# A change to a kernel

A Trainium2 kernel in raw Bass. Each change is traced through the code before it is run; then its result is given, and at the end why.

## The inputs

The reference program's inputs, by name, type and shape:

~~~text
L0_attn_x: float32 [1, 2048, 256]
L0_attn_Wq: float32 [256, 256]
L0_attn_bq: float32 [256]
L0_attn_Wk: float32 [256, 64]
L0_attn_bk: float32 [64]
L0_attn_Wv: float32 [256, 64]
L0_attn_bv: float32 [64]
L0_attn_Wo: float32 [256, 256]
L0_attn_bo: float32 [256]
L0_ffn_gate_w: float32 [64, 256]
L0_ffn_experts_w1: float32 [64, 176, 256]
L0_ffn_experts_w2: float32 [64, 256, 176]
L0_ffn_shared_gate_up: float32 [704, 256]
L0_ffn_shared_down: float32 [256, 352]
~~~

## The kernel

This version passes the check below. Parts that the changes do not touch are left out, as marked.

~~~python
import concourse.bass as bass
from concourse import mybir
from contextlib import ExitStack
import numpy as np
T, H = 2048, 256
NH, NKV, HD = 16, 4, 16
E, I, K = 64, 176, 6
SI = 2 * I
P = 128
NT = T // P
QB = 512
NB = T // QB
J = NH // NKV
HI = I // 2
CH = H // P
UNITS = NB * NKV
NFILL = 8
MROWS = 3
NBLK = 160
SLOTS = NBLK * P
STEP = 8
ROWS = T * K
RW = H + 1
EPS = 1e-5
TWO_ONES = float(np.array([0x3F803F80], np.uint32).view(np.float32)[0])
BIG = -1.0e30
def preln_attention_moe(nc, x, w_qkv, b_q, b_k, b_v, b_o, w_o, gate, w_sh1, w_sh2, w1, w2, trig, cst, out):
    f32, bf16, i32, u32 = mybir.dt.float32, mybir.dt.bfloat16, mybir.dt.int32, mybir.dt.uint32
    ALU, ACT, AX = mybir.AluOpType, mybir.ActivationFunctionType, mybir.AxisListType
    ds = bass.ds
    q_d = nc.dram_tensor("rotated_q", [NB, J, NKV, HD, QB], bf16).ap()
    k_d = nc.dram_tensor("rotated_k", [NB, NKV, HD, QB], bf16).ap()
    xs_d = nc.dram_tensor("slot_rows", [SLOTS, RW], f32).ap()
    y_d = nc.dram_tensor("expert_rows", [ROWS, H], f32).ap()
    ctx = ExitStack()
    with ctx:
        def sb(name, shape, dt=f32):
            return ctx.enter_context(nc.sbuf_tensor(name, shape, dt))
        def sem(name):
            return ctx.enter_context(nc.semaphore(name))
        x_sb = sb("x_sb", [P, NT * H])
# ... lines 42 to 44 left out
        wo = sb("wo", [P, NKV, H])
        gate_sb = sb("gate_sb", [P, CH, E])
# ... lines 47 to 58 left out
        ident16 = sb("ident16", [P, P], bf16)
        kmask16 = sb("kmask16", [P, P], bf16)
        stats = sb("stats", [P, NT, 6])
        mv = sb("mv", [P, NT * 2])
        rstd = sb("rstd", [P, NT])
        rs_tmp = sb("rs_tmp", [P, 2, NT])
        xn = sb("xn", [P, 4, H])
        xnT = sb("xnT", [P, CH, QB])
        q_aug = sb("q_aug", [P, UNITS, QB], bf16)
        k_pad = sb("k_pad", [P, J, NKV * T], bf16)
        v_all = sb("v_all", [P, NKV * NT * 32])
        v_cur = sb("v_cur", [P, NT, 32])
        p_ring = sb("p_ring", [P, 8, QB])
        o_nrm = sb("o_nrm", [P, UNITS * QB])
        cos, sin = o_nrm[:, 0:T], o_nrm[:, T:2 * T]
        rot = o_nrm[:, 2 * T:4 * T].bitcast(bf16).rearrange("p (a t) -> p a t", a=4)
        xn2T = sb("xn2T", [P, CH, T])
        m_part = sb("m_part", [P, 16, NB])
        m_row, m_neg, m_r1, m_r2 = sb("m_row", [P, 16]), sb("m_neg", [P, 16]), sb("m_r1", [P, 16]), sb("m_r2", [P, 16])
# ... lines 78 to 83 left out
        places = {"k_pad": [k_pad[:, :, :].rearrange("p a b -> p (a b)").bitcast(f32), 0, J * NKV * T // 2],
                  "o_nrm": [o_nrm[:, :], 0, UNITS * QB],
                  "p_ring": [p_ring[:, :, :].rearrange("p a b -> p (a b)"), 0, 8 * QB],
                  "q_aug": [q_aug[:, :, :].rearrange("p a b -> p (a b)").bitcast(f32), 0, UNITS * QB // 2]}
        def lt(n, dt=f32, rows=P, where="k_pad"):
            ap, at, size = places[where]
            places[where][1] += n
            assert at + n <= size, where
            return ap[0:rows, at:at + n] if dt == f32 else ap[0:rows, at:at + n].bitcast(dt)
        hs = lt(4 * QB, rows=HI).rearrange("p (m t) -> p m t", m=4)
        hot = lt(NT * K * E // 2, bf16)
        hot_v = hot.rearrange("p (n k e) -> p n k e", n=NT, k=K)
        cum, spare, ones_row = lt(T, rows=E), lt(T), lt(T, rows=E)
        hotT = spare[0:E, :]
        stage = [lt(K * RW, where="o_nrm").rearrange("p (k w) -> p k w", k=K) for _ in range(2)]
        xn2_all = p_ring[:, :, :].rearrange("p a b -> p (a b)")
        lg = [xn_flat[:, h * 8 * E:(h + 1) * 8 * E] for h in range(2)]
        ex = [xnT[:, h, :] for h in range(2)]
        pr = lt(8 * E)
        row8, sum8, sum6 = [lt(8) for _ in range(2)], lt(8), lt(8)
        top8, idx8, idxf = lt(64), lt(64, u32), lt(64)
        wts = lt(NT * K)
        slot, slot_i = lt(NT * K), lt(NT * K, i32)
        row_i, row_f = lt(NT * K, i32), lt(NT * K)
        cnt = lt(8, rows=E)
        past_end = lt(NBLK, rows=E)
        eob = lt(NBLK, i32, rows=1)
        sg = lt(2 * QB, rows=HI).rearrange("p (a t) -> p a t", a=2)
        w1s = [lt(CH * I, where="q_aug").rearrange("p (c i) -> p c i", c=CH) for _ in range(4)]
        w2s = [lt(2 * H, rows=HI, where="q_aug").rearrange("p (c n) -> p c n", c=2) for _ in range(4)]
        ids_y = [lt(1, i32) for _ in range(STEP)]
        xg, ys = [lt(RW, where="o_nrm") for _ in range(STEP)], [spare[:, n * H:(n + 1) * H] for n in range(STEP)]
        xgT = [lt(H, where="o_nrm") for _ in range(2)]
        hT = [lt(2 * P, rows=HI, where="o_nrm") for _ in range(2)]
        prod = o_nrm[:, UNITS * QB - NT * K * E // 2:]
        yk = [o_nrm[:, n * K * H:(n + 1) * K * H] for n in range(4)]
        acc = [o_nrm[:, 4 * K * H + n * H:4 * K * H + (n + 1) * H] for n in range(4)]
        bank = [ctx.enter_context(nc.psum_tensor(f"bank{n}", [P, 512], f32)) for n in range(8)]
        bank16 = [b[:, :].bitcast(bf16) for b in bank]
        S_Q = bank[0:4]
        S_K = bank[4:6]
        C_BANKS = [bank[n] for n in (0, 1, 6, 7)]
        PV = bank[6]
        passed = sem("passed")
        ld_x = [sem(f"ld_x{n}") for n in range(4)]
        (ld_w, ld_qkv, k_ones, rot_stored, zero_set, ld_c, ld_late, consts16, q_zeroed, k_zeroed,
         v_ones, dve, pool) = map(sem, (
            "ld_w", "ld_qkv", "k_ones", "rot_stored", "zero_set", "ld_c", "ld_late", "consts16", "q_zeroed", "k_zeroed",
            "v_ones", "dve_chain", "pool_chain"))
        (xn_ready, xn_used, xnT_ready, q_mm, k_mm, v_mm, rot_terms, rot_done, qk_placed, v_done) = map(sem, (
            "xn_ready", "xn_used", "xnT_ready", "q_mm", "k_mm", "v_mm", "rot_terms", "rot_done",
            "qk_placed", "v_done"))
        (sq_ready, sq_used, sk_ready, p_ready, pv_done, v_staged, max_ready, split_done, mT_ready,
         mrow_placed, o_done, pv_copied, sums_moved, inverted, inv_moved, scale_ready,
         scale_row_set, xb_done) = map(sem, (
            "sq_ready", "sq_used", "sk_ready", "p_ready", "pv_done", "v_staged", "max_ready", "split_done",
            "mT_ready", "mrow_placed", "o_done", "pv_copied", "sums_moved", "inverted",
            "inv_moved", "scale_ready", "scale_row_set", "xb_done"))
        (wo_mm, x1_done, xn2_ready, xn2_used, xn2T_ready, logit_mm, logit_sub,
         exp_done, hot_ready) = map(sem, (
            "wo_mm", "x1_done", "xn2_ready", "xn2_used", "xn2T_ready",
            "logit_mm", "logit_sub", "exp_done", "hot_ready"))
        (hot_mm, hotT_done, late_consts, padded, base_mm, slotT_ready, slotT_mm, past_ready, eob_mm,
         eob_ready, slot_ready, filled, fill_set, staged) = map(sem, (
            "hot_mm", "hotT_done", "late_consts", "padded", "base_mm", "slotT_ready", "slotT_mm",
            "past_ready", "eob_mm", "eob_ready", "slot_ready", "filled", "fill_set", "staged"))
        scattered = [sem(f"scattered{n}") for n in range(2)]
        (sh_mm, sg_ready, hs_ready, shd_mm, sh_added) = map(sem, (
# ... lines 152 to 158 left out
        out_stored = [sem(f"out_stored{n}") for n in range(4)]
        def wait(eng, s, value):
            if not isinstance(value, int) or value > 0:
                eng.wait_ge(s, value)
        def wait_apart(eng, s, value):
            wait(eng, s, value)
            if not isinstance(value, int):
                eng.sem_inc(passed, 1)
        class Chain:
            def __init__(self, eng, s):
                self.eng, self.s, self.base, self.n = eng, s, 0, 0
            def link(self, ins):
                self.n += 1
                ins.then_inc(self.s, 1)
                wait_apart(self.eng, self.s, self.base + self.n)
            def enter(self, step, per):
                self.start, self.per = self.base + self.n, per
                self.base, self.n = step * per + self.start, 0
            def leave(self, steps):
                assert self.n == self.per
                self.base, self.n = self.start + steps * self.per, 0
        def key_tiles(b):
            return 4 * (b + 1)
        def tiles_before(b, g):
            return g * key_tiles(b) + 8 * b * (b + 1)
        def maxes_before(b, g):
            return g * (16 * (b + 1)) + 32 * b * (b + 1)
        def max_chunks(b):
            return [(tt, c, j) for tt in range(4) for c in range(b + 1) for j in range(J)]
        def chunks_beside(b, mb):
            widths = [QB + 256 - P * max(0, st - 4 * b) for st in range(key_tiles(b))]
            costs = [QB + 64 if c < mb else P * (tt + 1) + 64 for tt, c, _ in max_chunks(mb)]
            beside, n, done = [], 0, 0
            for st in range(len(widths)):
                start = n
                while n < len(costs) and (done + costs[n]) * sum(widths) <= sum(widths[:st + 1]) * sum(costs):
                    done += costs[n]
                    n += 1
                beside.append(range(start, n))
            return beside
        def sk_bank(mb, n):
            return S_K[n % 2] if mb is not None else (S_K + S_Q)[n % 4]
# ... lines 201 to 215 left out
        def heads_of(odd):
            return heads2[:, ds(odd * QB, QB)]
        def has_next(mb, mg):
            return mb is not None or mg == 0
        block = ctx.enter_context(nc.Block())
        @block.sync
        def _(sp):
# ... lines 223 to 232 left out
            sp.dma_start(bo[:, :], b_o).then_inc(ld_w, 16)
            sp.dma_start(o_nrm[:, 0:2 * T], trig).then_inc(ld_w, 16)
            sp.dma_start(wo[:, :, :], w_o).then_inc(ld_late, 16)
            sp.dma_start(gate_sb[:, :, :], gate).then_inc(ld_late, 16)
            sp.dma_start(sh1[:, :, :], w_sh1).then_inc(ld_late, 16)
            sp.dma_start(sh2[:, :, :], w_sh2).then_inc(ld_late, 16)
# ... lines 239 to 255 left out
            def sums_out(u, odd):
                wait_apart(sp, pv_copied, u + 1)
                wait(sp, inverted, u)
                for j in range(J):
                    sp.dma_start(sums[32 * j:32 * j + 32, :],
                                 heads2[32 * j + HD:32 * j + HD + 1, ds(odd * QB, QB)].rearrange("p (r c) -> p r c", c=16)).then_inc(sums_moved, 16)
            def inverses_back(u):
                wait_apart(sp, inverted, u + 1)
                wait(sp, scale_ready, u)
                for j in range(J):
                    sp.dma_start(scale_row[32 * j:32 * j + 1, :].rearrange("p (r c) -> p r c", c=16),
                                 inv_sums[32 * j:32 * j + 32, :]).then_inc(inv_moved, 16)
            def body(b, g, mb, mg, odd):
                if not (isinstance(g, int) and b + g == 0):
                    sums_out(g + (4 * b - 1), odd * -1 + 1)
                    inverses_back(g + (4 * b - 1))
# ... lines 272 to 276 left out
            def load_weights(it, s):
                expert = sp.value_load(eob[0:1, ds(it * STEP + s, 1)], min_val=0, max_val=E - 1)
                sp.wait_ge(down_mm, it * STEP + (s + 1))
                sp.dma_start(w1s[s % 4].unsqueeze(1), w1[:, ds(expert, 1), :, :]).then_inc(w_loaded[s % 4], 16)
                sp.dma_start(w2s[s % 4].unsqueeze(1), w2[:, ds(expert, 1), :, :]).then_inc(w_loaded[s % 4], 16)
# ... lines 282 to 292 left out
        def _(gp):
# ... lines 294 to 307 left out
            def stage_v(b, g):
                nst, before = key_tiles(b), tiles_before(b, g)
                for st in range(nst):
                    wait_apart(gp, pv_done, before + (st + 1 - nst))
                    nc.gpsimd.tensor_copy(v_cur[:, nst - 1 - st, :], v_all[:, ds(g * (NT * 32) + st * 32, 32)]).then_inc(v_staged, 1)
            def split(u):
                part = [m_stage[:, :, :].rearrange("p t (j r) -> p t j r", j=J)[:, :, :, r] for r in range(MROWS)]
                neg, r1, r2 = (t[:, :].rearrange("p (t j) -> p t j", t=4) for t in (m_neg, m_r1, m_r2))
                gp.wait_ge(max_ready, u + 1)
                wait_apart(gp, mT_ready, u)
                chain.link(nc.gpsimd.tensor_scalar(m_neg[:, :], m_row[:, :], -1.0, None, ALU.mult))
                chain.link(nc.gpsimd.tensor_copy(part[0], neg))
                chain.link(nc.gpsimd.tensor_tensor(r1, neg, part[0], ALU.subtract))
                chain.link(nc.gpsimd.tensor_copy(part[1], r1))
                chain.link(nc.gpsimd.tensor_tensor(r2, r1, part[1], ALU.subtract))
                nc.gpsimd.tensor_copy(part[2], r2).then_inc(split_done, 1)
            def normalise(u, odd):
                gp.wait_ge(scale_ready, u + 1)
                nc.gpsimd.tensor_tensor(o_nrm[:, ds(u * QB, QB)], heads_of(odd), scale, ALU.mult).then_inc(o_done, 1)
            def body(b, g, mb, mg, odd):
                if has_next(mb, mg):
                    chain.base, chain.n = g * 5 + (split_links + 5 * (4 * b + 1)), 0
                    split(g + (4 * b + 1))
                stage_v(b, g)
                if not (isinstance(g, int) and 4 * b + g < 2) and (mb is not None or mg == 0):
                    normalise(g + (4 * b - 2), odd)
                if mb is None:
                    normalise(g + (4 * b - 1), 1 - odd)
# ... lines 336 to 338 left out
            for n in range(NT):
                nc.gpsimd.tensor_tensor(x_sb[:, n * H:(n + 1) * H], x_sb[:, n * H:(n + 1) * H], bo[:, :], ALU.add
                                        ).then_inc(xb_done, 1)
            split_links = chain.n
            split(0)
# ... lines 344 to 351 left out
            nc.gpsimd.tensor_copy(row_f, row_i).then_inc(late_consts, 1)
            gp.wait_ge(filled, 16 * NFILL)
            gp.wait_ge(slot_ready, 1)
            for n in range(NT):
# ... lines 356 to 361 left out
            def scatter(it, s):
                gp.wait_ge(idy_ready, it * STEP + (s + 1 + STEP))
                wait_apart(gp, y_ready, it * STEP + (s + 3))
                gp.indirect_dma_start(
                    out=y_d[:, :], out_offset=bass.IndirectOffsetOnAxis(ap=ids_y[s].bitcast(u32), axis=0),
                    in_=ys[s], in_offset=None, bounds_check=ROWS - 1, oob_is_err=False).then_inc(y_stored[s], 16)
# ... lines 368 to 371 left out
        def _(act):
            act.wait_ge(zero_set, 1)
            for j in range(J):
                nc.scalar.copy(k_pad[:, j, :].bitcast(f32), zero[:, :].to_broadcast([P, NKV * T // 2])).then_inc(k_zeroed, 1)
            act.sem_inc(xnT_ready, 2)
            with act.Fori(0, NB) as b:
                act.wait_ge(xn_used, b * 4 + 8)
                act.wait_ge(v_mm, b + 1)
                for c in range(CH):
                    nc.scalar.copy(xnT[:, c, :], bank[c][:, :]).then_inc(xnT_ready, 1)
            def place_max_rows(u, j):
                act.wait_ge(mT_ready, u + 1)
                rows = slice(32 * j, 32 * j + MROWS)
                nc.scalar.copy(q_aug[rows, ds(u, 1), :].rearrange("p u t -> p (u t)"), bank16[7][rows, 0:QB]
                               ).then_inc(mrow_placed, 1)
            xs_fill = xs_d.rearrange("(b p) w -> p b w", p=P)
            act.wait_ge(fill_set, 1)
            act.wait_ge(rot_done, NB * 4 + 4)
            def body(b, g, mb, mg, odd):
                before = tiles_before(b, g)
                for st in range(key_tiles(b)):
                    if st == key_tiles(b) // 2:
                        if b >= NB - NFILL // NKV:
                            n = NBLK // NFILL
                            act.dma_start(xs_fill[:, ds(g * n + (b - NB + NFILL // NKV) * (NKV * n), n), :],
                                          fill.unsqueeze(1).to_broadcast([P, n, RW])).then_inc(filled, 16)
                    at = 128 * max(0, st - 4 * b)
                    for j in range(J):
                        chunk = 4 * st + j
                        act.wait_ge(sk_ready, before * 4 + (chunk + 1))
                        if j == 0:
                            wait(act, pv_done, before + (st - 1))
                        nc.scalar.activation(p_ring[:, chunk % 8, at:QB], sk_bank(mb, chunk)[:, at:QB], ACT.Exp).then_inc(p_ready, 1)
                        if st == key_tiles(b) // 2 and has_next(mb, mg):
                            place_max_rows(g + (4 * b + 1), j)
                    if st == 0:
                        copy_heads(before, g + (4 * b - 1), odd * -1 + 1)
            def copy_heads(tiles, u, odd):
                wait(act, pv_done, tiles)
                wait(act, o_done, u - 1)
                if not isinstance(u, int) or u >= 0:
                    nc.scalar.copy(heads_of(odd), PV[:, :]).then_inc(pv_copied, 1)
            for j in range(J):
                place_max_rows(0, j)
            bodies(act, body)
            copy_heads(tiles_before(NB - 1, NKV), UNITS - 1, 1)
            for b in range(NB):
                act.wait_ge(xn2_used, b + 1)
                for c in range(CH):
                    nc.scalar.copy(xn2T[:, c, b * QB:(b + 1) * QB], bank[2 + 2 * (b % 2) + c][:, :]).then_inc(xn2T_ready, 1)
            for h in range(2):
                act.wait_ge(logit_sub, h + 1)
                nc.scalar.activation(ex[h], lg[h], ACT.Exp).then_inc(exp_done, 1)
            for n in range(4):
                act.wait_ge(hot_mm, n + 1)
                nc.scalar.copy(hotT[:, n * QB:(n + 1) * QB], bank[n][0:E, :]).then_inc(hotT_done, 1)
            def stage_tile(b, m):
                if not isinstance(b, int) or 4 * b + m >= 2:
                    act.wait_ge(scattered[m % 2], b * (32 * K) + m // 2 * (16 * K))
                nc.scalar.copy(stage[m % 2][:, :, 0:H], xn2_all[:, ds(b * (4 * H) + m * H, H)].unsqueeze(1).to_broadcast([P, K, H]))
                nc.scalar.copy(stage[m % 2][:, :, H], row_f[:, ds(b * (4 * K) + m * K, K)]).then_inc(staged, 1)
            def gates_and_tiles(b, more):
                for m in range(4):
                    act.wait_ge(sh_mm, b * 4 + (m + 1))
                    act.wait_ge(hs_ready, b * 4 + (m + 1))
                    nc.scalar.activation(sg[:, m % 2, :], bank[m % 2][0:HI, :], ACT.Silu).then_inc(sg_ready, 1)
                    if m == 0:
                        stage_tile(b, 2)
                    if m == 2:
                        stage_tile(b, 3)
                if more:
                    stage_tile(b + 1, 0)
                    stage_tile(b + 1, 1)
            act.wait_ge(late_consts, 2)
            act.wait_ge(xn2_ready, NT)
            stage_tile(0, 0)
            stage_tile(0, 1)
            gates_and_tiles(0, True)
            with act.Fori(1, NB - 1) as b:
                gates_and_tiles(b, True)
# ... lines 452 to 455 left out
            def load_rows(it, s):
                act.wait_ge(idy_ready, it * STEP + (s + 1))
                act.dma_start(xg[s].unsqueeze(1), xs_v[:, ds(it * STEP + s, 1), :]).then_inc(xg_loaded[s], 16)
            def silu(it, s):
                act.wait_ge(up_mm, it * STEP + (s + 3))
                act.wait_ge(down_mm, it * STEP + (s + 3))
                nc.scalar.activation(hT[s % 2], bank[2 + s % 2][0:HI, 0:2 * P], ACT.Silu).then_inc(h_ready, 1)
            def copy_y(it, s):
                act.wait_ge(down_mm, it * STEP + (s + 5))
                wait(act, y_stored[s], it * 16)
                nc.scalar.copy(ys[s], bank[4 + s % 2][:, 0:H]).then_inc(y_ready, 1)
            act.sem_inc(h_ready, 2)
            act.sem_inc(y_ready, 2)
# ... lines 469 to 471 left out
            def silu_and_copy(it):
                for s in range(STEP):
                    silu(it + (s + 1) // STEP, (s + 1) % STEP)
                    load_rows(it + (s + 6) // STEP, (s + 6) % STEP)
                    copy_y(it, s)
# ... lines 477 to 495 left out
        def _(v):
# ... lines 497 to 502 left out
            nc.vector.tensor_copy(kmask16[:, :], kmask).then_inc(consts16, 1)
            def inv_sqrt(n, at=0):
                var, y, y2, half = mv_all[:, at:at + n, 1], rstd[:, at:at + n], rs_tmp[:, 0, 0:n], rs_tmp[:, 1, 0:n]
                link(nc.vector.tensor_scalar(half, var, EPS, None, ALU.add))
                link(nc.vector.tensor_scalar(y2.bitcast(i32), half.bitcast(i32), 1, None, ALU.logical_shift_right))
                nc.vector.tensor_scalar(half, half, 0.5, None, ALU.mult)
                link(nc.vector.tensor_scalar(y.bitcast(i32), y2.bitcast(i32), -1.0, float(0x5F3759DF), ALU.mult, ALU.add))
                for _ in range(3):
                    link(nc.vector.scalar_tensor_tensor(y2, y, -1.0, y, ALU.mult, ALU.mult))
                    link(nc.vector.tensor_tensor(y2, y2, half, ALU.mult))
                    link(nc.vector.scalar_tensor_tensor(y, y2, 1.5, y, ALU.add, ALU.mult))
            mv_all = mv[:, :].rearrange("p (n w) -> p n w", w=2)
            def statistics(tiles):
                for n in tiles:
                    if n % 4 == 0:
                        v.wait_ge(ld_x[n // 4], 16)
                    last = nc.vector.bn_stats(stats[:, n, :], x_sb[:, n * H:(n + 1) * H])
                link(last)
                for n in tiles:
                    last = nc.vector.bn_aggr(mv[:, 2 * n:2 * n + 2], stats[:, n, :])
                link(last)
                inv_sqrt(len(tiles), tiles[0])
            def normalise_rows(b, used):
                wait(v, xn_used, used)
                for tt in range(4):
                    nc.vector.tensor_scalar(xn[:, tt, :], x_sb[:, ds(b * (4 * H) + tt * H, H)], mv[:, ds(b * 8 + 2 * tt, 1)],
                                            rstd[:, ds(b * 4 + tt, 1)], ALU.subtract, ALU.mult).then_inc(xn_ready, 1)
            v_rows = v_all[:, :].rearrange("p (g m) -> p g m", g=NKV)
            def biases_and_rotation(b):
                for part, (mm, rows, even, odd) in enumerate((
                        (q_mm, P, (bank[2], slice(0, P), bq[:, 0:1]), (bank[3], slice(0, P), bq[:, 1:2])),
                        (k_mm, 32, (bank[4], slice(0, 32), bk[0:32, :]), (bank[4], slice(32, 64), bk[32:64, :])))):
                    v.wait_ge(rot_done, b * 4 + (2 * part + 2))
                    v.wait_ge(mm, b + 1)
                    for n, ((src, at, bias), tabl) in enumerate(((even, cos), (odd, sin), (even, sin), (odd, cos))):
                        nc.vector.scalar_tensor_tensor(p_ring[0:rows, 4 * part + n, :], src[at, :], bias,
                                                       tabl[at, ds(b * QB, QB)], ALU.add, ALU.mult).then_inc(rot_terms, 1)
                v.wait_ge(v_mm, b + 2)
                v_ps = bank[6][:, 0:4 * NKV * HD].rearrange("p (n g d) -> p n g d", n=4, g=NKV)
# ... lines 542 to 558 left out
            def row_max(b, g, n):
                tt, c, j = max_chunks(b)[n]
                src = S_Q[n % 4]
                at = m_part[:, tt * J + j, c:c + 1]
                if c < b:
                    v.wait_ge(sq_ready, maxes_before(b, g) + (n + 1))
                    nc.vector.reduce_max(at, src[:, :], AX.X).then_inc(sq_used, 1)
                else:
                    w = 128 * (tt + 1)
                    wait_apart(v, sq_ready, maxes_before(b, g) + (n + 1))
                    nc.vector.tensor_tensor_reduce(out=src[:, 0:w], in0=src[:, 0:w], in1=qmask[:, 512 - w:512], scale=1.0,
                                                   scalar=-3.0e38, op0=ALU.add, op1=ALU.max, accum_out=at).then_inc(sq_used, 1)
            def row_max_all(b, g, u, between=None):
                wait_apart(v, max_ready, u)
                for n in range(16 * (b + 1)):
                    row_max(b, g, n)
                    if between:
                        between(n + 1)
                v.wait_ge(sq_used, maxes_before(b, g) + 16 * (b + 1))
                wait(v, split_done, u)
                nc.vector.reduce_max(m_row[:, :], m_part[:, :, 0:b + 1], AX.X).then_inc(max_ready, 1)
            def invert_sums(u):
                v.wait_ge(sums_moved, (u + 1) * (16 * J))
                nc.vector.reciprocal(inv_sums[:, :], sums[:, :]).then_inc(inverted, 1)
            def spread_scale(u):
                v.wait_ge(inv_moved, (u + 1) * (16 * J))
                wait_apart(v, o_done, u)
                nc.vector.stream_shuffle(scale, scale_row, [0] * 32).then_inc(scale_ready, 1)
            def body(b, g, mb, mg, odd):
                first, u = isinstance(g, int) and b == 0, g + 4 * b
                if mb is None:
                    if mg == 0:
                        spread_scale(u - 2)
                    invert_sums(u - 1)
                    spread_scale(u - 1)
                    return
                def between(n):
                    if n == 6 * (mb + 1) and not (first and g < 2):
                        spread_scale(u - 2)
                row_max_all(mb, mg, u + 2, between)
                if not (first and g < 1):
                    invert_sums(u - 1)
            row_max_all(0, 0, 0)
            row_max_all(0, 1, 1)
            bodies(v, body)
            def residual(n):
                xs = x_sb[:, n * H:(n + 1) * H]
                v.wait_ge(wo_mm, n + 1)
                nc.vector.tensor_tensor(xs, C_BANKS[n % 4][:, 0:H], xs, ALU.add).then_inc(x1_done, 1)
                if n % 8:
                    statistics2(n - 1)
            def statistics2(n):
                v.wait_ge(x1_done, n + 1)
                return nc.vector.bn_stats(stats[:, n, :], x_sb[:, n * H:(n + 1) * H])
            invert_sums(UNITS - 1)
            v.wait_ge(xb_done, NT)
            for n in range(4):
                residual(n)
            spread_scale(UNITS - 1)
            for h in range(2):
                tiles = range(8 * h, 8 * h + 8)
                for n in tiles:
                    if n >= 4:
                        residual(n)
                link(statistics2(8 * h + 7))
                for n in tiles:
                    last = nc.vector.bn_aggr(mv[:, 2 * n:2 * n + 2], stats[:, n, :])
                link(last)
                inv_sqrt(8, 8 * h)
                for n in tiles:
                    nc.vector.tensor_scalar(xn2_all[:, n * H:(n + 1) * H], x_sb[:, n * H:(n + 1) * H], mv[:, 2 * n:2 * n + 1],
                                            rstd[:, n:n + 1], ALU.subtract, ALU.mult).then_inc(xn2_ready, 1)
            def each(t):
                return t.rearrange("p (n e) -> p n e", n=8)
            v.wait_ge(filled, 16 * NFILL)
            for h in range(2):
                v.wait_ge(logit_mm, h + 1)
                logits = each(bank[6 + h][:, :])
                link(nc.vector.reduce_max(row8[h], logits, AX.X))
                nc.vector.tensor_tensor(each(lg[h]), logits, row8[h].unsqueeze(2).to_broadcast([P, 8, E]), ALU.subtract
                                        ).then_inc(logit_sub, 1)
            for h in range(2):
                v.wait_ge(exp_done, h + 1)
                link(nc.vector.reduce_sum(sum8, each(ex[h]), AX.X))
                link(nc.vector.reciprocal(sum8, sum8))
                link(nc.vector.tensor_tensor(each(pr), each(ex[h]), sum8.unsqueeze(2).to_broadcast([P, 8, E]), ALU.mult))
                for t in range(8):
                    last = nc.vector.max(top8[:, 8 * t:8 * t + 8], pr[:, E * t:E * t + E])
                link(last)
                for t in range(8):
                    last = nc.vector.max_index(idx8[:, 8 * t:8 * t + 8], top8[:, 8 * t:8 * t + 8], pr[:, E * t:E * t + E])
                link(last)
                link(nc.vector.reduce_sum(sum6, each(top8)[:, :, 0:K], AX.X))
                link(nc.vector.reciprocal(sum6, sum6))
                link(nc.vector.tensor_tensor(each(wts[:, h * 8 * K:(h + 1) * 8 * K]), each(top8)[:, :, 0:K],
                                             sum6.unsqueeze(2).to_broadcast([P, 8, K]), ALU.mult))
                link(nc.vector.tensor_copy(idxf, idx8))
                nc.vector.tensor_tensor(hot_v[:, 8 * h:8 * h + 8], iota_e.unsqueeze(1).unsqueeze(1).to_broadcast([P, 8, K, E]),
                                        each(idxf)[:, :, 0:K].unsqueeze(3).to_broadcast([P, 8, K, E]), ALU.is_equal
                                        ).then_inc(hot_ready, 1)
            v.wait_ge(hotT_done, 4)
            v.wait_ge(late_consts, 2)
            link(nc.vector.tensor_tensor_scan(cum, ones_row, hotT, 0.0, ALU.mult, ALU.add))
            c_int = cnt.bitcast(i32)
            link(nc.vector.tensor_scalar(c_int[:, 0:1], cum[:, T - 1:T], float(P - 1), None, ALU.add))
            link(nc.vector.tensor_scalar(c_int[:, 1:2], c_int[:, 0:1], -P, None, ALU.bitwise_and))
            nc.vector.tensor_copy(cnt[:, 2:3], c_int[:, 1:2]).then_inc(padded, 1)
            v.wait_ge(base_mm, 1)
            nc.vector.tensor_copy(cnt[:, 4:5], bank[5][0:E, 1:2])
            link(nc.vector.tensor_scalar(cnt[:, 3:4], bank[5][0:E, 0:1], -1.0, None, ALU.add))
            nc.vector.tensor_scalar(past_end, blk_start, cnt[:, 4:5], None, ALU.is_ge).then_inc(past_ready, 1)
            nc.vector.tensor_scalar(cum, cum, cnt[:, 3:4], None, ALU.add).then_inc(slotT_ready, 1)
            prod_v = prod.rearrange("p (n k e) -> p n k e", n=8, k=K)
            for h in range(2):
                v.wait_ge(slotT_mm, h + 1)
                slots = bank[6 + h][:, :].rearrange("p (n e) -> p n e", n=8).unsqueeze(2).to_broadcast([P, 8, K, E])
                link(nc.vector.tensor_tensor(prod_v, hot_v[:, 8 * h:8 * h + 8], slots, ALU.mult))
                link(nc.vector.reduce_sum(slot[:, h * 8 * K:(h + 1) * 8 * K].rearrange("p (n k) -> p n k", k=K), prod_v, AX.X))
            nc.vector.tensor_copy(slot_i, slot).then_inc(slot_ready, 1)
            v.wait_ge(eob_mm, 1)
            link(nc.vector.tensor_scalar(past_end[0:1, :], bank[5][0:1, 2:2 + NBLK], float(E - 1), None, ALU.min))
            nc.vector.tensor_copy(eob, past_end[0:1, :]).then_inc(eob_ready, 1)
            v.sem_inc(hs_ready, 2)
            v.sem_inc(sh_added, 2)
            with v.Fori(0, NB) as b:
                v.wait_ge(shd_mm, b * 4 + 4)
                for m in range(4):
                    v.wait_ge(sg_ready, b * 4 + (m + 1))
                    nc.vector.tensor_tensor(hs[:, m, :], bank[2 + m % 2][0:HI, :], sg[:, m % 2, :], ALU.mult).then_inc(hs_ready, 1)
                for tt in range(4):
                    xs = x_sb[:, ds(b * (4 * H) + tt * H, H)]
                    v.wait_ge(shd_mm, b * 4 + (tt + 5))
                    nc.vector.tensor_tensor(xs, bank[4 + tt % 2][:, 0:H], xs, ALU.add).then_inc(sh_added, 1)
            def rows_T(it, s):
                v.wait_ge(xg_T, it * STEP + (s + 5))
                v.wait_ge(up_mm, it * STEP + (s + 1))
                nc.vector.tensor_copy(xgT[s % 2], bank[s % 2][:, 0:H]).then_inc(xgT_ready, 1)
                wait(v, y_stored[s], it * 16)
                nc.vector.tensor_copy(ids_y[s], xg[s][:, H:RW]).then_inc(idy_ready, 1)
            v.sem_inc(xgT_ready, 2)
            v.sem_inc(idy_ready, STEP)
            def blocks(it):
                for s in range(STEP):
                    rows_T(it, s)
# ... lines 703 to 708 left out
            with v.Fori(0, NT // 4) as it:
                chain.enter(it, 4 * (K - 1))
                for pair in range(2):
                    for k in range(K):
                        for h in (2 * pair, 2 * pair + 1):
# ... lines 714 to 716 left out
                            else:
                                wait_apart(v, dve, chain.base + chain.n - (1 if k < K - 1 or h % 2 == 0 else 0))
                            prev = x_sb[:, ds(it * (4 * H) + h * H, H)] if k == 0 else acc[h]
                            ins = nc.vector.scalar_tensor_tensor(acc[h], yk[h][:, k * H:(k + 1) * H],
# ... lines 721 to 728 left out
        def _(pe):
            def mm(o, lhsT, rhs, first=True, last=True):
                return nc.tensor.matmul(o, lhsT, rhs, start=first, stop=last)
            pe.wait_ge(ld_c, 16)
# ... lines 733 to 735 left out
            def rows_to_T(b):
                for tt in range(4):
                    pe.wait_ge(xn_ready, b * 4 + (tt + 1))
                    for c in range(CH):
                        last = nc.tensor.transpose(bank[c][:, tt * P:(tt + 1) * P], xn[:, tt, c * P:(c + 1) * P], ident)
                    last.then_inc(xn_used, 1)
            def qkv(b):
                pe.wait_ge(xnT_ready, b * 2 + 4)
                cols = ((2, 0, P, None, -4), (3, P, P, q_mm, None), (4, 2 * P, 64, k_mm, 0))
                for bk_n, at, m, done, used in cols:
                    if used is not None:
                        wait(pe, rot_terms, b * 8 + used)
                    for c in range(CH):
                        last = mm(bank[bk_n][0:m, :], wqkv[:, c, at:at + m], xnT[:, c, :], c == 0, c == CH - 1)
# ... lines 750 to 764 left out
            def score_q(b, g, n):
                tt, c, j = max_chunks(b)[n]
                w = QB if c < b else 128 * (tt + 1)
                before = maxes_before(b, g)
                wait(pe, sq_used, before + (n - 3))
                mm(S_Q[n % 4][:, 0:w], q_aug[:, ds(g + 4 * b, 1), tt * P:(tt + 1) * P].rearrange("p u t -> p (u t)"),
                   k_pad[:, j, ds(g * T + c * QB, w)]).then_inc(sq_ready, 1)
            def score_k(b, g, mb, st, j):
                n, before = 4 * st + j, tiles_before(b, g)
                at = 128 * max(0, st - 4 * b)
                diagonal = st >= 4 * b
                wait(pe, p_ready, before * 4 + (n - 1 if mb is not None or n < 2 else n - 3))
                o = sk_bank(mb, n)
                last = mm(o[:, at:QB], k_pad[:, j, ds(g * T + st * P, P)],
                          q_aug[:, ds(g + 4 * b, 1), at:QB].rearrange("p u t -> p (u t)"), True, not diagonal)
                if diagonal:
                    last = mm(o[:, at:at + P], ident16[:, :], kmask16[:, :], False, True)
                last.then_inc(sk_ready, 1)
            def p_times_v(b, g, st, j):
                before = tiles_before(b, g)
                at = 128 * max(0, st - 4 * b)
                pe.wait_ge(p_ready, before * 4 + (4 * st + j + 1))
                if j == 0:
                    pe.wait_ge(v_staged, before + (st + 1))
                    if st == 0:
                        wait(pe, pv_copied, g + 4 * b)
                last = mm(PV[32 * j:32 * j + 32, at:QB], v_cur[:, key_tiles(b) - 1 - st, :], p_ring[:, (4 * st + j) % 8, at:QB],
                          st == 0, False)
                if j == J - 1:
                    last.then_inc(pv_done, 1)
            def last_p_times_v(tiles, j):
                pe.wait_ge(p_ready, tiles * 4 + (j - 3))
                if j == 0:
                    pe.wait_ge(v_staged, tiles)
                last = mm(PV[32 * j:32 * j + 32, QB - P:QB], v_cur[:, 0, :], p_ring[:, 4 + j, QB - P:QB], False, True)
                if j == J - 1:
                    last.then_inc(pv_done, 1)
            def transpose_max(u):
                pe.wait_ge(split_done, u + 1)
                wait(pe, mrow_placed, u * J)
                for tt in range(4):
                    last = nc.tensor.transpose(bank16[7][:, tt * P:(tt + 1) * P], m_stage[:, tt, :], ident16[:, :])
                last.then_inc(mT_ready, 1)
            def body(b, g, mb, mg, odd):
                nst = key_tiles(b)
                beside = chunks_beside(b, mb) if mb is not None else [()] * nst
                if mb is not None:
                    pe.wait_ge(qk_placed, 32 * J * (mb + 2))
                else:
                    pe.wait_ge(sq_used, maxes_before(NB, 0))
                pe.wait_ge(mrow_placed, g * J + (4 * b + 1) * J)
                for st in range(nst):
                    if st == nst // 2 and has_next(mb, mg):
                        transpose_max(g + (4 * b + 1))
                    todo = beside[st]
                    for j in range(J):
                        score_k(b, g, mb, st, j)
                        for n in todo[len(todo) * j // J:len(todo) * (j + 1) // J]:
                            score_q(mb, mg, n)
                        if st:
                            p_times_v(b, g, st - 1, j)
                        elif not (isinstance(g, int) and b + g == 0):
                            last_p_times_v(tiles_before(b, g), j)
            pe.wait_ge(consts16, 1)
            pe.wait_ge(v_done, NB + 1)
            pe.wait_ge(qk_placed, 32 * J * 2)
            for g in range(2):
                for n in range(16):
                    score_q(0, g, n)
            transpose_max(0)
            bodies(pe, body)
            for j in range(J):
                last_p_times_v(tiles_before(NB - 1, NKV), j)
            pe.wait_ge(ld_late, 16 * 4)
            for n in range(NT):
                if n % 4 == 0:
                    pe.wait_ge(o_done, n // 4 * NKV + NKV)
                if n == 2:
                    pe.wait_ge(pv_copied, UNITS)
                wait(pe, x1_done, n - 3)
                for g in range(NKV):
                    at = (n // 4 * NKV + g) * QB + n % 4 * P
                    last = mm(C_BANKS[n % 4][:, 0:H], o_nrm[:, at:at + P], wo[:, g, :], g == 0, g == NKV - 1)
                last.then_inc(wo_mm, 1)
            def xn2_to_T(b):
                wait(pe, xn2T_ready, 2 * (b - 1))
                for n in range(4 * b, 4 * b + 4):
                    pe.wait_ge(xn2_ready, n + 1)
                    for c in range(CH):
                        last = nc.tensor.transpose(bank[2 + 2 * (b % 2) + c][:, n % 4 * P:(n % 4 + 1) * P],
                                                   xn2_all[:, n * H + c * P:n * H + (c + 1) * P], ident)
                last.then_inc(xn2_used, 1)
            xn2_to_T(0)
            for b in range(NB):
                if b + 1 < NB:
                    xn2_to_T(b + 1)
                if b == 0:
                    pe.wait_ge(x1_done, NT)
                pe.wait_ge(xn2T_ready, 2 * b + 2)
                for n in range(4 * b, 4 * b + 4):
                    for c in range(CH):
                        last = mm(bank[6 + n // 8][:, n % 8 * E:(n % 8 + 1) * E], xn2T[:, c, n * P:(n + 1) * P], gate_sb[:, c, :],
                                  c == 0, c == CH - 1)
                if b % 2:
                    last.then_inc(logit_mm, 1)
            for n in range(NT):
                pe.wait_ge(hot_ready, n // 8 + 1)
                for k in range(K):
                    last = mm(bank[n // 4][0:E, n % 4 * P:(n % 4 + 1) * P], hot_v[:, n, k, :], ident16[:, :], k == 0, k == K - 1)
                if n % 4 == 3:
                    last.then_inc(hot_mm, 1)
            pe.wait_ge(padded, 1)
            mm(bank[5][0:E, 0:1], tri_before, cnt[:, 2:3])
            mm(bank[5][0:E, 1:2], tri_upto, cnt[:, 2:3]).then_inc(base_mm, 1)
            pe.wait_ge(past_ready, 1)
            mm(bank[5][0:1, 2:2 + NBLK], ones_col, past_end).then_inc(eob_mm, 1)
            pe.wait_ge(slotT_ready, 1)
            for n in range(NT):
                last = nc.tensor.transpose(bank[6 + n // 8][:, n % 8 * E:(n % 8 + 1) * E], cum[:, n * P:(n + 1) * P], ident[0:E, 0:E])
                if n % 8 == 7:
                    last.then_inc(slotT_mm, 1)
            pe.wait_ge(eob_ready, 1)
            pe.sem_inc(shd_mm, 4)
            with pe.Fori(0, NB) as b:
                for m in range(4):
                    pe.wait_ge(hs_ready, b * 4 + (m + 1))
                    for half in range(2):
                        at = half * SI + m * HI
                        for c in range(CH):
                            last = mm(bank[2 * half + m % 2][0:HI, :], sh1[:, c, at:at + HI], xn2T[:, c, ds(b * QB, QB)],
                                      c == 0, c == CH - 1)
                    last.then_inc(sh_mm, 1)
                pe.wait_ge(hs_ready, b * 4 + 6)
                for tt in range(4):
                    pe.wait_ge(sh_added, b * 4 + (tt + 1))
                    for m in range(4):
                        last = mm(bank[4 + tt % 2][:, 0:H], hs[:, m, tt * P:(tt + 1) * P], sh2[:, m, :], m == 0, m == 3)
                    last.then_inc(shd_mm, 1)
            def rows_T(it, s):
                pe.wait_ge(xg_loaded[s], it * 16 + 16)
                pe.wait_ge(xgT_ready, it * STEP + (s + 1))
                for c in range(CH):
                    last = nc.tensor.transpose(bank[s % 2][:, c * P:(c + 1) * P], xg[s][:, c * P:(c + 1) * P], ident)
                last.then_inc(xg_T, 1)
            def up(it, s):
                pe.wait_ge(w_loaded[s % 4], it * (STEP // 4 * 32) + (s // 4 * 32 + 32))
                pe.wait_ge(xgT_ready, it * STEP + (s + 3))
                pe.wait_ge(h_ready, it * STEP + (s + 1))
                for i in range(2):
                    for c in range(CH):
                        last = mm(bank[2 + s % 2][0:HI, i * P:(i + 1) * P], w1s[s % 4][:, c, i * HI:(i + 1) * HI],
                                  xgT[s % 2][:, c * P:(c + 1) * P], c == 0, c == CH - 1)
                last.then_inc(up_mm, 1)
            def down(it, s):
                pe.wait_ge(h_ready, it * STEP + (s + 3))
                pe.wait_ge(y_ready, it * STEP + (s + 1))
                for i in range(2):
                    last = mm(bank[4 + s % 2][:, 0:H], hT[s % 2][:, i * P:(i + 1) * P], w2s[s % 4][:, i, :], i == 0, i == 1)
                last.then_inc(down_mm, 1)
            pe.wait_ge(sh_added, NT + 2)
# ... lines 925 to 942 left out
_INS = ["x", "w_qkv", "b_q", "b_k", "b_v", "b_o", "w_o", "gate", "w_sh1", "w_sh2", "w1", "w2", "trig", "cst"]
def constants():
    freqs = (np.float32(10000.0) ** -(np.arange(0, H, 2, dtype=np.float32) / np.float32(H)))[:HD // 2]
    ang = np.outer(freqs, np.arange(T, dtype=np.float32)).astype(np.float32)
    rows = np.tile(ang.astype(np.float64), (P // (HD // 2), 1))
# ... lines 948 to 960 left out
    def chunks(w, rows):
        return w.reshape(-1, rows, w.shape[-1]).transpose(1, 0, 2)
    def q_cols(w):
        w = w.reshape(-1, NKV, J, HD // 2, 2).transpose(0, 2, 1, 3, 4)
        return [w[..., n].reshape(w.shape[0], -1) for n in range(2)]
    def k_cols(w):
        w = w.reshape(-1, NKV, HD // 2, 2)
        return [w[..., n].reshape(w.shape[0], -1) for n in range(2)]
# ... lines 969 to 972 left out
    wo = np.zeros((J, 32, NKV, H), np.float32)
# ... lines 974 to 991 left out
def kernel(**inputs):
    import concourse.bacc as _bacc
    from concourse.bass_utils import run_bass_kernel_spmd as _run
    arrays = {f"in_{k}": np.ascontiguousarray(v) for k, v in laid_out({k: np.asarray(v) for k, v in inputs.items()}).items()}
    nc = _bacc.Bacc("TRN2", target_bir_lowering=False, num_devices=1)
    args = [nc.dram_tensor(f"in_{n}", arrays[f"in_{n}"].shape, mybir.dt.from_np(arrays[f"in_{n}"].dtype),
                           kind="ExternalInput").ap() for n in _INS]
    out = nc.dram_tensor("out", (1, T, H), mybir.dt.float32, kind="ExternalOutput").ap()
    preln_attention_moe(nc, *args, out)
    r = _run(nc, [arrays], core_ids=[0])
    return r.results[0]["out"]
~~~

## The check

Each version is built for the chip and then run in the instruction-level simulator with its race detector on. The run must end, and the outputs must be finite and agree with the reference within bounds. A version can fail by a data race, a semaphore race, a deadlock, NaN or inf, wrong values, a read of memory that it has not written, or a refusal by the build. The simulator fills memory that was never written with NaN and refuses most reads of bytes that still belong to an earlier tile. The race detector takes semaphore waits and drains, with what follows from them, as order. Queue order serves between TensorE's matmuls and transposes, except in the row-tile case below; on another engine it does not order a compute instruction's write after an earlier compute instruction's read, whatever the distance. It also counts as data races, when nothing orders them, two engines on one PSUM bank and 32-partition quadrant, reads included; two matmuls from different row tiles of one tiling mode into one bank and quadrant; and two Pool instructions in which different Q7 cores both read or both write the same 16 partitions, the cores being counted from each operand's start partition. A wait on an engine's compute instruction covers its earlier compute instructions. Most reads of SBUF or PSUM bytes last written under another tensor's name are refused, padding included.

## Change 1, to the kernel above

~~~diff
--- before.py
+++ after.py
@@ -122,7 +122,8 @@
         bank16 = [b[:, :].bitcast(bf16) for b in bank]
         S_Q = bank[0:4]
         S_K = bank[4:6]
-        C_BANKS = [bank[n] for n in (0, 1, 6, 7)]
+        WO_BANK = [(0, 1, 6, 7)[n % 4] for n in range(8)] + [(0, 1, 6)[n % 3] for n in range(8, NT)]
+        LOGIT_BANK = (7, 0)
         PV = bank[6]
         passed = sem("passed")
         ld_x = [sem(f"ld_x{n}") for n in range(4)]
@@ -419,12 +420,12 @@
                 act.wait_ge(xn2_used, b + 1)
                 for c in range(CH):
                     nc.scalar.copy(xn2T[:, c, b * QB:(b + 1) * QB], bank[2 + 2 * (b % 2) + c][:, :]).then_inc(xn2T_ready, 1)
-            for h in range(2):
-                act.wait_ge(logit_sub, h + 1)
-                nc.scalar.activation(ex[h], lg[h], ACT.Exp).then_inc(exp_done, 1)
+                if b % 2:
+                    act.wait_ge(logit_sub, b // 2 + 1)
+                    nc.scalar.activation(ex[b // 2], lg[b // 2], ACT.Exp).then_inc(exp_done, 1)
             for n in range(4):
                 act.wait_ge(hot_mm, n + 1)
-                nc.scalar.copy(hotT[:, n * QB:(n + 1) * QB], bank[n][0:E, :]).then_inc(hotT_done, 1)
+                nc.scalar.copy(hotT[:, n * QB:(n + 1) * QB], bank[1 + n][0:E, :]).then_inc(hotT_done, 1)
             def stage_tile(b, m):
                 if not isinstance(b, int) or 4 * b + m >= 2:
                     act.wait_ge(scattered[m % 2], b * (32 * K) + m // 2 * (16 * K))
@@ -604,40 +605,23 @@
             def residual(n):
                 xs = x_sb[:, n * H:(n + 1) * H]
                 v.wait_ge(wo_mm, n + 1)
-                nc.vector.tensor_tensor(xs, C_BANKS[n % 4][:, 0:H], xs, ALU.add).then_inc(x1_done, 1)
+                nc.vector.tensor_tensor(xs, bank[WO_BANK[n]][:, 0:H], xs, ALU.add).then_inc(x1_done, 1)
                 if n % 8:
                     statistics2(n - 1)
             def statistics2(n):
                 v.wait_ge(x1_done, n + 1)
                 return nc.vector.bn_stats(stats[:, n, :], x_sb[:, n * H:(n + 1) * H])
-            invert_sums(UNITS - 1)
-            v.wait_ge(xb_done, NT)
-            for n in range(4):
-                residual(n)
-            spread_scale(UNITS - 1)
-            for h in range(2):
-                tiles = range(8 * h, 8 * h + 8)
-                for n in tiles:
-                    if n >= 4:
-                        residual(n)
-                link(statistics2(8 * h + 7))
-                for n in tiles:
-                    last = nc.vector.bn_aggr(mv[:, 2 * n:2 * n + 2], stats[:, n, :])
-                link(last)
-                inv_sqrt(8, 8 * h)
-                for n in tiles:
-                    nc.vector.tensor_scalar(xn2_all[:, n * H:(n + 1) * H], x_sb[:, n * H:(n + 1) * H], mv[:, 2 * n:2 * n + 1],
-                                            rstd[:, n:n + 1], ALU.subtract, ALU.mult).then_inc(xn2_ready, 1)
             def each(t):
                 return t.rearrange("p (n e) -> p n e", n=8)
-            v.wait_ge(filled, 16 * NFILL)
-            for h in range(2):
+            def router_logits(h):
+                v.wait_ge(filled, 16 * NFILL)
+                v.wait_ge(o_done, UNITS)
                 v.wait_ge(logit_mm, h + 1)
-                logits = each(bank[6 + h][:, :])
+                logits = each(bank[LOGIT_BANK[h]][:, :])
                 link(nc.vector.reduce_max(row8[h], logits, AX.X))
                 nc.vector.tensor_tensor(each(lg[h]), logits, row8[h].unsqueeze(2).to_broadcast([P, 8, E]), ALU.subtract
                                         ).then_inc(logit_sub, 1)
-            for h in range(2):
+            def router_choice(h):
                 v.wait_ge(exp_done, h + 1)
                 link(nc.vector.reduce_sum(sum8, each(ex[h]), AX.X))
                 link(nc.vector.reciprocal(sum8, sum8))
@@ -656,6 +640,29 @@
                 nc.vector.tensor_tensor(hot_v[:, 8 * h:8 * h + 8], iota_e.unsqueeze(1).unsqueeze(1).to_broadcast([P, 8, K, E]),
                                         each(idxf)[:, :, 0:K].unsqueeze(3).to_broadcast([P, 8, K, E]), ALU.is_equal
                                         ).then_inc(hot_ready, 1)
+            invert_sums(UNITS - 1)
+            v.wait_ge(xb_done, NT)
+            for n in range(4):
+                residual(n)
+            spread_scale(UNITS - 1)
+            for h in range(2):
+                tiles = range(8 * h, 8 * h + 8)
+                for n in tiles:
+                    if n >= 4:
+                        residual(n)
+                    if n == 11:
+                        router_logits(0)
+                link(statistics2(8 * h + 7))
+                for n in tiles:
+                    last = nc.vector.bn_aggr(mv[:, 2 * n:2 * n + 2], stats[:, n, :])
+                link(last)
+                inv_sqrt(8, 8 * h)
+                for n in tiles:
+                    nc.vector.tensor_scalar(xn2_all[:, n * H:(n + 1) * H], x_sb[:, n * H:(n + 1) * H], mv[:, 2 * n:2 * n + 1],
+                                            rstd[:, n:n + 1], ALU.subtract, ALU.mult).then_inc(xn2_ready, 1)
+            router_choice(0)
+            router_logits(1)
+            router_choice(1)
             v.wait_ge(hotT_done, 4)
             v.wait_ge(late_consts, 2)
             link(nc.vector.tensor_tensor_scan(cum, ones_row, hotT, 0.0, ALU.mult, ALU.add))
@@ -836,15 +843,16 @@
             for j in range(J):
                 last_p_times_v(tiles_before(NB - 1, NKV), j)
             pe.wait_ge(ld_late, 16 * 4)
-            for n in range(NT):
+            def output_projection(n):
                 if n % 4 == 0:
                     pe.wait_ge(o_done, n // 4 * NKV + NKV)
                 if n == 2:
                     pe.wait_ge(pv_copied, UNITS)
-                wait(pe, x1_done, n - 3)
+                if WO_BANK[n] in WO_BANK[:n]:
+                    pe.wait_ge(x1_done, n - WO_BANK[:n][::-1].index(WO_BANK[n]))
                 for g in range(NKV):
                     at = (n // 4 * NKV + g) * QB + n % 4 * P
-                    last = mm(C_BANKS[n % 4][:, 0:H], o_nrm[:, at:at + P], wo[:, g, :], g == 0, g == NKV - 1)
+                    last = mm(bank[WO_BANK[n]][:, 0:H], o_nrm[:, at:at + P], wo[:, g, :], g == 0, g == NKV - 1)
                 last.then_inc(wo_mm, 1)
             def xn2_to_T(b):
                 wait(pe, xn2T_ready, 2 * (b - 1))
@@ -854,23 +862,31 @@
                         last = nc.tensor.transpose(bank[2 + 2 * (b % 2) + c][:, n % 4 * P:(n % 4 + 1) * P],
                                                    xn2_all[:, n * H + c * P:n * H + (c + 1) * P], ident)
                 last.then_inc(xn2_used, 1)
-            xn2_to_T(0)
-            for b in range(NB):
-                if b + 1 < NB:
-                    xn2_to_T(b + 1)
-                if b == 0:
-                    pe.wait_ge(x1_done, NT)
+            def router_products(b):
+                pe.wait_ge(x1_done, 8 if b < 2 else NT)
                 pe.wait_ge(xn2T_ready, 2 * b + 2)
                 for n in range(4 * b, 4 * b + 4):
                     for c in range(CH):
-                        last = mm(bank[6 + n // 8][:, n % 8 * E:(n % 8 + 1) * E], xn2T[:, c, n * P:(n + 1) * P], gate_sb[:, c, :],
-                                  c == 0, c == CH - 1)
+                        last = mm(bank[LOGIT_BANK[b // 2]][:, n % 8 * E:(n % 8 + 1) * E], xn2T[:, c, n * P:(n + 1) * P],
+                                  gate_sb[:, c, :], c == 0, c == CH - 1)
                 if b % 2:
                     last.then_inc(logit_mm, 1)
+            for n in range(12):
+                output_projection(n)
+            xn2_to_T(0)
+            xn2_to_T(1)
+            router_products(0)
+            router_products(1)
+            for n in range(12, NT):
+                output_projection(n)
+            xn2_to_T(2)
+            xn2_to_T(3)
+            router_products(2)
+            router_products(3)
             for n in range(NT):
                 pe.wait_ge(hot_ready, n // 8 + 1)
                 for k in range(K):
-                    last = mm(bank[n // 4][0:E, n % 4 * P:(n % 4 + 1) * P], hot_v[:, n, k, :], ident16[:, :], k == 0, k == K - 1)
+                    last = mm(bank[1 + n // 4][0:E, n % 4 * P:(n % 4 + 1) * P], hot_v[:, n, k, :], ident16[:, :], k == 0, k == K - 1)
                 if n % 4 == 3:
                     last.then_inc(hot_mm, 1)
             pe.wait_ge(padded, 1)
~~~

### Trace

1. Hunks in order.
- Bank names: `C_BANKS` goes; `WO_BANK` (16 entries) and `LOGIT_BANK = (7, 0)` come.
- Scalar: the two Exp of `lg` move into the xn2T copy loop at odd b; the `hotT` copies read `bank[1 + n]`.
- Vector: `residual` uses `WO_BANK[n]`; the logits and choice loops become functions, with an added `o_done` wait; `router_logits(0)` runs after residual 11, the rest after both halves.
- TensorE: projections split 0..11 and 12..15, with the first two transposes and router products between; the bank-reuse wait is computed; the `x1_done` wait is 8 or NT; the hot matmuls write `bank[1 + n // 4]`.

2. Bank table by hand. n = 0..7 gives 0,1,6,7,0,1,6,7. n = 8..15 with n % 3 = 2,0,1,2,0,1,2,0 gives 6,0,1,6,0,1,6,0. Bank 7 is last projected into at n = 7. Every index exists, and 256 fp32 columns fit one bank.

3. Reuse waits: `pe.wait_ge(x1_done, n - WO_BANK[:n][::-1].index(WO_BANK[n]))`. A reversed index r means last use n-1-r, so n-r is that use's residual count.
- n = 4: bank 0, r = 3, wait 1.
- n = 8: bank 6, r = 1, wait 7, so residual 6 has read.
- n = 9: last use 4, wait 5. n = 10: last use 5, wait 6. n = 11: last use 8, wait 9.
- n = 12: last use 9, wait 10. n = 13: 11. n = 14: last use 11, wait 12. n = 15: last use 12, wait 13.

Each wait covers the last reader of its bank, and `x1_done` is raised only by `residual`. No write meets a Vector read in the same bank.

4. Do the first uses n = 0..3 still have their guards? Banks 0 and 1 held scores. The last `p_times_v` calls waited for every `p_ready`, and the last body waited for `sq_used`. Bank 6 keeps `if n == 2: pe.wait_ge(pv_copied, UNITS)`. Bank 7 held the max transposes, whose readers raise `mrow_placed`, awaited in the last body. Nothing is lost here.

5. Bank 7 for logits 0. `router_products(0)` runs `pe.wait_ge(x1_done, 8 if b < 2 else NT)`. Count 8 means residual 7, bank 7's last reader, has completed. Projections 12..15 never touch bank 7. Vector reads it after `logit_mm` 1; the next TensorE write there is the slot transpose of n = 8..15, after `slotT_ready`, which follows both choices on Vector. Ordered at both ends.

6. Bank 0 for logits 1. Its last projection is n = 15; `router_products(2)` waits `x1_done` 16. Vector reads it after `logit_mm` 2. Could the hot matmuls collide while `hot_ready` is only 1 and Vector is still reading bank 0? They now write banks 1..4, so n = 0..7 go to 1 and 2 and bank 0 is untouched. The next writer is the shared-expert loop after `eob_ready`, later on Vector than both logits reads.

7. Are banks 1..4 free at the hot matmuls? Bank 1: residual 13, covered by `x1_done` 16. Banks 2, 3 (block 2) and 4, 5 (block 3): Scalar copies raise `xn2T_ready` to 8, and `router_products(3)` waits 2*3+2 = 8. The Scalar reader `bank[1 + n][0:E, :]` waits `hot_mm` n+1, raised after tokens 4n..4n+3, which sit in bank 1+n. Bank 4 is used next by shared down-projection; `hotT_done` 4 was awaited by Vector before `padded`, and TensorE later waits `eob_ready`. Bank 5's base matmuls come after the block 3 copies.

8. Accumulation bits: does a `start` clear an open group? The Trainium skill states that the first matmul clears the whole bank's bits in the quadrants written. Logit groups and hot groups each finish their two or six matmuls before the next starts in that bank, and cleared bits leave the data. Values survive.

9. Deadlock, walked. TensorE issues 0..7; Vector does residuals 0..3, then `spread_scale(15)`, then 4..7. Projection 11 needs `x1_done` 9, meaning residual 8, which needs only `wo_mm` 9. Before it, Vector finishes half 0 and raises `xn2_ready` to 8, with no need of TensorE beyond `wo_mm` 8. Residuals 9..11 follow on `wo_mm` 12. Vector then waits `logit_mm` 1.
TensorE meanwhile does `xn2_to_T(0)`, `(1)`: `xn2_ready` 8 is there, and `xn2T_ready` waits are -2 and 0, skipped. Scalar copies b = 0 and b = 1 before its `logit_sub` 1 wait, so `xn2T_ready` reaches 4; products 0 and 1 run and `logit_mm` becomes 1.

10. The other half of the loop. Vector also waits `o_done` 16: Pool needs `scale_ready` 16, raised by `spread_scale(UNITS - 1)` earlier on Vector, and the heads copied by Scalar before its xn2T loop. `filled` comes from Scalar DMAs issued before. So `logit_sub` 1 is raised, Scalar passes b = 1, TensorE projects 12..15 with `o_done` 16, Vector runs residuals 12..15 and normalises tiles 8..15. `xn2_to_T(2)` waits 2, `(3)` waits 4, both met. Scalar copies b = 2 and 3 before waiting `logit_sub` 2. Vector's `router_choice(0)` needs `exp_done` 1, which Scalar raised at b = 1; `router_logits(1)` then needs `logit_mm` 2. The cycle does not close on itself.

11. Earlier writes of shared memory. `lg[0]` (in `xn_flat`), `row8[0]` (over `k_pad`) and `ex[0]` (in `xnT`) are now written before `x1_done` 16. Formerly `logit_mm` carried `o_done` 16 through projection 12; products 0 no longer carry it, and `v.wait_ge(o_done, UNITS)` restores it before the first write. Thus Pool reads of heads and scale have ended, together with the DMAs and shuffle feeding `scale`; `filled` covers the fill source. `k_pad` reads by the score matmuls precede the projections on TensorE, and `wo_mm` waits cover them. `ex[0]` is written after `logit_sub` 1, so it inherits these. Which tensors alias `xn` and `xnT` is left out (lines 78 to 83); the printed waits cover all users shown.

12. Which o_nrm overlays are touched early? `stage` is written after `xn2_ready` 16, behind `wo_mm` 16, hence all projection reads. `prod` comes later still. Pool's last normalises write `o_nrm`, and projections 12..15 wait for them at n = 12.

13. Vector's own order. `link` in `router_logits(0)` waits for `row8[0]`, then the subtract runs; neighbours are bn_stats of tile 10 and residual 12, on other bytes. `link(statistics2(15))` still covers every bn_stats of the half. `pr`, `sum8`, `top8` and `idxf` are shared by the two choices, but the calls are in the old relative order with links between, and a later linked wait covers the earlier unlinked hot write before `idxf` is rewritten. The link total is unchanged, so later chain counts hold.

14. Half 0 data for TensorE: `xn2_all` lies on `p_ring`, last read by `last_p_times_v`, before projection 0, so covered by `wo_mm`. Scalar's `p_ring` writes were awaited by TensorE. The hot one-hots of half 1 are disjoint from those TensorE reads at `hot_ready` 1.

15. Weighing. No fault was met. The riskiest new access is the early Vector write of `lg[0]` and Scalar write of `ex[0]` over attention scratch, closed by `v.wait_ge(o_done, UNITS)`; second is bank 7 for logits 0, closed by the `x1_done` 8 wait. The remaining doubt is the unprinted aliases and any unprinted user of `C_BANKS`. The forecast is that the version will pass.

Verdict before the run: it passes the check (chance of passing: 88 in 100).

### Result

The version passed the check.

## Why change 1 passed

A near version failed with a data race:

~~~text
RaceCondition: Single-core race (core 0)
WRITE(xn) without proper synchronization with prior op READ(xn) which is Pool instruction #319, but this WRITE is only synchronized with Pool instructions through #318.
Prior Instruction I-2002 :  PL TensorTensor wait:S[scale_ready]>=16 out=[dt.float32@o_nrm_set+7680:[[8192, 128], [1, 512]]] in=[dt.float32@xnT_set+512:[[1024, 128], [1, 512]], dt.float32@xn_set:[[1024, 128], [1, 512]]] op=AluOpType.mult  update:S[o_done]++1
[cut]
~~~

From that version to this one:

~~~diff
--- before.py
+++ after.py
@@ -616,4 +616,5 @@
             def router_logits(h):
                 v.wait_ge(filled, 16 * NFILL)
+                v.wait_ge(o_done, UNITS)
                 v.wait_ge(logit_mm, h + 1)
                 logits = each(bank[LOGIT_BANK[h]][:, :])
~~~

The riskiest place is the early `router_logits(0)`, now run after residual 11. Its subtract writes `lg[0]`, 512 fp32 columns of `xn`, where the attention phase keeps `scale`. The message shows Pool's last `normalise` reading `xn_set` with 512 columns and writing `o_nrm_set+7680`, which is 15*512, so u = 15.

Before the change, `logit_mm` came after projection 12, which waits `o_done` 16, so the write was ordered. Now `logit_mm` 1 needs only projections 0 to 11, the last of which sits behind `o_done` 12. Vector's own `spread_scale(UNITS - 1)` waits only `o_done` 15. That fits the message: synchronized through #318 but not #319. The message does not print the writer; the subtract into `lg[0]` is likely.

The line `v.wait_ge(o_done, UNITS)` is the only difference between the two versions and asks for 16. `ex[0]` follows `logit_sub`, so it inherits the order.

The rule comes from the check and the message: a write on one engine needs a semaphore path from an earlier read on another. Banks hold too: bank 7 is last projected into at n = 7 and guarded by `x1_done` 8, and the hot matmuls moved to banks 1 to 4, clear of bank 0's logits.

On a chip. No chip run of this version is shown, and a pass in the simulator leaves that open.

The trace in hindsight. Step 11 decided it: it saw that `logit_mm` 1 lost the `o_done` 16 that projection 12 had carried, and named the restoring wait. The recounted reuse waits (1, 7, 5, 6, 9, 10, 11, 12, 13) and banks match the code. Step 11 left the aliases in `xn` and `xnT` open because their lines are not printed; the near version's message settles that the last `normalise` reads `xn` from its start, and the pass settles the simulator's view of the rest.

To carry over. When a consumer is moved ahead of part of the work it used to follow, list the semaphore counts that its old wait carried indirectly, and check that scratch memory it overwrites is still guarded to the last reader, not the one before.
